# A change to a kernel

A Trainium2 kernel in raw Bass. Each change is traced through the code before it is run; then its result is given, and at the end why.

## The inputs

From the reference program:

~~~python
kernel_name = 'mk_xattn_ffn_d1_seqx_r4_2eec75'
~~~

The reference program's inputs, by name, type and shape:

~~~text
x: float32 [32, 128, 512]
ctx_2048: float32 [32, 128, 512]
L0_xattn_Wq: float32 [128, 128]
L0_xattn_bq: float32 [128]
L0_xattn_Wk: float32 [128, 128]
L0_xattn_bk: float32 [128]
L0_xattn_Wv: float32 [128, 128]
L0_xattn_bv: float32 [128]
L0_xattn_Wo: float32 [128, 128]
L0_xattn_bo: float32 [128]
L0_ffn_w_gate: float32 [2048, 512]
L0_ffn_w_up: float32 [2048, 512]
L0_ffn_w_down: float32 [512, 2048]
~~~

## The kernel

This version passes the check below. Parts that the changes do not touch are left out, as marked.

~~~python
import numpy as np
import concourse.bass as bass
from concourse import mybir
from contextlib import ExitStack
F32 = mybir.dt.float32
BF16 = mybir.dt.bfloat16
ALU = mybir.AluOpType
ACT = mybir.ActivationFunctionType
AXX = mybir.AxisListType.X
B, CH, T = 32, 128, 512
NH, DH = 8, 16
ROPE = DH // 2
INTER = 2048
HC, IC = T // 128, INTER // 128
KC = T // 128
LN_EPS, Q_EPS = 1e-5, 1e-5
ROUND = 12582912.0
SCALE = float(DH) ** -0.5
Q_TERMS = (0, 0, 1, 1, 0, 2)
K_TERMS = (0, 1, 0, 1, 2, 0)
STACK = len(Q_TERMS) * DH
RING = ["y1", "y2", "y3", "xqT", "gate0", "up0", "gate1", "up1", "gate2", "up2", "gate3", "up3", "yT0", "yT1",
        "q", "qr", "k", "kr", "down", "zT0", "v", "zT1", "zT2", "zT3", "wo", "y0", "mT"]
NRING = 3
assert len(RING) % NRING == 0
STAGE_OF = {"xqT": "gateup", "q": "project", "qr": "project", "k": "project", "kr": "project", "v": "project",
            "mT": "maxima", "wo": "attend", "down": "down"}
LAG = {"load": -2, "project": -1, "maxima": 0, "attend": 1, "gateup": 2, "down": 3}
LOOP_FROM, LOOP_TO = 4, 30
def stage_of(name):
    if name in STAGE_OF:
        return STAGE_OF[name]
    return "gateup" if name[:2] in ("ga", "up", "zT") or name == "y0" else "down"
class Step:
    def __init__(self, t, parity):
        self.t, self.parity = t, parity
    def on(self, stage):
        return not isinstance(self.t, int) or 0 <= self.t - LAG[stage] < B
    def batch(self, stage):
        return self.t - LAG[stage]
    def slot(self, stage):
        return (self.parity - LAG[stage]) % 2
    def back(self, n=1):
        return Step(self.t - n, (self.parity - n) % 2)
    def uses(self, name):
        bank = RING.index(name) % NRING
        mine = [n for n in RING if RING.index(n) % NRING == bank]
        whole = lambda t: sum(Step(t, 0).on(stage_of(n)) for n in mine)
        here = sum(self.on(stage_of(n)) for n in mine[:mine.index(name)])
        if isinstance(self.t, int):
            return sum(whole(t) for t in range(-1, self.t)) + here
        return (self.t - LOOP_FROM) * len(mine) + (sum(whole(t) for t in range(-1, LOOP_FROM)) + here)
def run_steps(engine, step):
    for t in range(-2, LOOP_FROM):
        step(Step(t, t % 2))
    with engine.Fori(LOOP_FROM, LOOP_TO - 1, 2) as t:
        step(Step(t, LOOP_FROM % 2))
        step(Step(t + 1, (LOOP_FROM + 1) % 2))
    for t in range(LOOP_TO, B + LAG["down"]):
        step(Step(t, t % 2))
def wait(engine, sem, value):
    if not isinstance(value, int) or value > 0:
        engine.wait_ge(sem, value)
class Chain:
    def __init__(self, sem, per):
        self.sem, self.per, self.n, self.base = sem, per, 0, 0
    def start(self, batch):
        assert self.n in (0, self.per), (self.n, self.per)
        self.n, self.base = 0, batch * self.per
    def link(self, engine, ins, before_special=False):
        ins.then_inc(self.sem, 1)
        self.n += 1
        engine.wait_ge(self.sem, self.base + self.n)
        if before_special:
            engine.nop(nofuse=True)
def layer(nc, x, ctx_in, wq_t, wqr_t, wk_t, wkr_t, wv_t, wo_t, wo_pad, bq, bqr, bk, bkr, bv, bo,
          wg_t, wu_t, wd_t, cos_t, sin_t, had_t, eye_t, out):
    stack = ExitStack()
    with stack:
        def sb(name, shape, dt):
            return stack.enter_context(nc.sbuf_tensor(name, shape, dt))
        def sem(name):
            return stack.enter_context(nc.semaphore(name))
        region = [sb(f"region{i}", [128, 8192], F32) for i in range(3)]
        stacks = region[0][:, :].bitcast(BF16).rearrange("p (s w h n) -> p s w h n", s=2, w=2, h=NH)
        q_stack = [stacks[:, s, 0] for s in range(2)]
        k_stack = [stacks[:, s, 1] for s in range(2)]
# ... lines 88 to 95 left out
        wg = sb("wg", [128, HC, INTER], BF16)
        wu = sb("wu", [128, HC, INTER], BF16)
        wd = sb("wd", [128, IC, T], BF16)
        proj_w = {n: sb("w_" + n, [128, 128], F32) for n in ("q", "qr", "k", "kr", "v")}
        wo_c = sb("wo_c", [128, 128], F32)
        wo_g = [sb(f"wo_g{g}", [128, 128], F32) for g in range(2)]
        proj_b = {n: sb("b_" + n, [128, 1], F32) for n in ("q", "qr", "k", "kr", "v", "o")}
        cos_s = sb("cos_s", [128, T], F32)
        sin_s = sb("sin_s", [128, T], F32)
        had = sb("had", [128, 128], F32)
        eye = sb("eye", [128, 128], F32)
        eye_b = sb("eye_b", [128, 128], BF16)
        ones = sb("ones", [128, 128], F32)
        half_neg = sb("half_neg", [128, 1], F32)
        absum = sb("absum", [128, 3], F32)
        w_mean = sb("w_mean", [128, 3], F32)
        w_inv = sb("w_inv", [128, 3], F32)
        w_half = sb("w_half", [128, 2], F32)
        out_bias = sb("out_bias", [128, 1], F32)
        x_in = sb("x_in", [128, 2, T], F32)
        c_in = sb("c_in", [128, 2, T], F32)
        xn = sb("xn", [128, T], F32)
        x_res = sb("x_res", [128, T], F32)
        parts = sb("parts", [128, 3, 2, T], BF16)
        v_ext = sb("v_ext", [128, 2, KC * NH * 32], F32)
        v_ext = [v_ext[:, s, :].rearrange("p (c h e) -> p c h e", c=KC, h=NH) for s in range(2)]
        maxima = sb("maxima", [128, KC, NH], F32)
        neg_max = sb("neg_max", [NH, T], BF16)
# ... lines 124 to 145 left out
        sc3 = sb("sc3", [128, 8], F32)
        ring = [stack.enter_context(nc.psum_tensor(f"ring{i}", [128, 512], F32)) for i in range(NRING)]
        s1_even = stack.enter_context(nc.psum_tensor("s1_even", [128, 512], F32))
        s1_odd = stack.enter_context(nc.psum_tensor("s1_odd", [128, 512], F32))
        s2 = [stack.enter_context(nc.psum_tensor(f"s2_{i}", [128, 512], F32)) for i in range(2)]
        pv = stack.enter_context(nc.psum_tensor("pv", [128, 512], F32))
        def bank(name):
            return ring[RING.index(name) % NRING]
        def begin(s, name):
            n = RING.index(name) % NRING
            wait(nc.tensor, ring_free[n], s.uses(name) + (n == 0))
        def end(name, ins):
            ins.then_inc(ring_full[RING.index(name) % NRING], 1)
        def full(engine, s, name):
            if s.on(stage_of(name)):
                n = RING.index(name) % NRING
                engine.wait_ge(ring_full[n], s.uses(name) + 1)
        def free(name, ins):
            return ins.then_inc(ring_free[RING.index(name) % NRING], 1)
        def moved(engine, s, name):
            if s.on(stage_of(name)):
                n = RING.index(name) % NRING
                engine.wait_ge(ring_free[n], s.uses(name) + 1 + (n == 0))
        ring_full = [sem(f"ring_full{i}") for i in range(NRING)]
        ring_free = [sem(f"ring_free{i}") for i in range(NRING)]
        consts_in, w_in = sem("consts_in"), [sem(f"w_in{i}") for i in range(3)]
        abs_done, mean_mm, scale_done = sem("abs_done"), sem("mean_mm"), sem("scale_done")
        setup_dve, setup_act, setup_pool = sem("setup_dve"), sem("setup_act"), sem("setup_pool")
        ternary_a = sem("ternary_a")
        loaded = [sem(f"loaded{i}") for i in range(2)]
        res_loaded = sem("res_loaded")
        var1_done, rstd1_done, xn_done = sem("var1_done"), sem("rstd1_done"), sem("xn_done")
        turned = sem("turned")
        part1, rest_done, part2, part3 = sem("part1"), sem("rest_done"), sem("part2"), sem("part3")
        stacked = sem("stacked")
        even_full, even_max = sem("even_full"), sem("even_max")
        odd_full, odd_copied, odd_max = sem("odd_full"), sem("odd_copied"), sem("odd_max")
        fold_chain = Chain(sem("fold_chain"), 12)
        max_stacked = sem("max_stacked")
        s2_full, exp_done, pv_done, attn_done = sem("s2_full"), sem("exp_done"), sem("pv_done"), sem("attn_done")
# ... lines 186 to 188 left out
        factor_done, rounded = sem("factor_done"), sem("rounded")
        yq_done, stored = sem("yq_done"), sem("stored")
        norm1_chain = Chain(sem("norm1_chain"), 2)
        attn_chain = Chain(sem("attn_chain"), 6)
        norm2_chain = Chain(sem("norm2_chain"), 10)
        quant_chain = Chain(sem("quant_chain"), 3)
        had8_steps = sem("had8_steps")
        N_CONST = 18
        block = stack.enter_context(nc.Block())
        @block.sync
        def _(sp):
            for dst, src in ((eye, eye_t), (had, had_t), (cos_s, cos_t), (sin_s, sin_t), (wo_c, wo_t),
                             (wo_g[0], wo_pad[0]), (wo_g[1], wo_pad[1]),
                             (proj_w["q"], wq_t), (proj_w["qr"], wqr_t), (proj_w["k"], wk_t),
                             (proj_w["kr"], wkr_t), (proj_w["v"], wv_t)):
                sp.dma_start(dst[:, :], src).then_inc(consts_in, 16)
            for n, src in (("q", bq), ("qr", bqr), ("k", bk), ("kr", bkr), ("v", bv), ("o", bo)):
                sp.dma_start(proj_b[n][:, :], src).then_inc(consts_in, 16)
            for i, (src, n) in enumerate(((wg_t, HC), (wu_t, HC), (wd_t, IC))):
                v = src.rearrange("(c p) n -> p c n", p=128)
                dst = region[i][:, :].rearrange("p (c n) -> p c n", c=n)
                sp.dma_start(dst, v).then_inc(w_in[i], 16)
            def step(s):
                if s.on("attend"):
                    a = s.batch("attend")
                    moved(sp, s.back(), "wo")
                    sp.nop(nofuse=True)
                    sp.dma_start(x_res[:, :], x[a]).then_inc(res_loaded, 16)
                if s.on("project"):
                    b, k = s.batch("project"), s.slot("project")
                    sp.wait_ge(part3, b + 1)
                    sp.nop(nofuse=True)
                    wait(sp, s2_full, 32 * (b - 1))
                    sp.nop(nofuse=True)
                    for w, (terms, dst) in enumerate(((Q_TERMS, q_stack[k]), (K_TERMS, k_stack[k]))):
                        for r, part in enumerate(terms):
                            sp.dma_start(dst[DH * r:DH * (r + 1), :, :], parts[:, part, w, :]) \
                              .then_inc(stacked, 16)
                if s.on("maxima"):
                    moved(sp, s, "mT")
                    sp.nop(nofuse=True)
                    sp.dma_start(q_stack[s.slot("maxima")][STACK:STACK + 1, :, :], neg_max[:, :]) \
                      .then_inc(max_stacked, 16)
                if s.on("down"):
                    d = s.batch("down")
                    moved(sp, s, "down")
                    sp.nop(nofuse=True)
                    sp.dma_start(out[d], o_sb[:, :]).then_inc(stored, 16)
                if s.on("load"):
                    b, k = s.batch("load"), s.slot("load")
                    wait(sp, xn_done, b - 1)
                    sp.nop(nofuse=True)
                    moved(sp, s.back(1), "v")
                    sp.nop(nofuse=True)
                    sp.dma_start(x_in[:, k, :], x[b]).then_inc(loaded[k], 16)
                    sp.dma_start(c_in[:, k, :], ctx_in[b]).then_inc(loaded[k], 16)
            sp.wait_ge(setup_dve, 1)
            run_steps(sp, step)
            sp.wait_ge(stored, 16 * B)
        @block.tensor
        def _(pe):
            pe.wait_ge(consts_in, 16 * N_CONST)
            pe.wait_ge(setup_pool, 1)
            pe.wait_ge(abs_done, 3)
            pe.matmul(ring[0][:, 0:3], ones[:, :], absum[:, :], start=True, stop=True)
            pe.matmul(ring[0][:, 4:5], wo_c[:, :], proj_b["v"][:, :], start=True, stop=True,
                      skip_group_check=True).then_inc(mean_mm, 1)
            def project(s, name):
                if not s.on("project"):
                    return
                b, k = s.batch("project"), s.slot("project")
                begin(s, name)
                if name == "q":
                    pe.wait_ge(xn_done, b + 1)
                if name == "k":
                    pe.wait_ge(loaded[k], 16 * (b - k) + 32)
                src = xn[:, :] if name in ("q", "qr") else c_in[:, k, :]
                if name == "v":
                    for c in range(KC):
                        last = pe.matmul(bank("v")[:, 128 * c:128 * (c + 1)], src[:, 128 * c:128 * (c + 1)],
                                         proj_w["v"][:, :], start=True, stop=True, skip_group_check=True)
                else:
                    last = pe.matmul(bank(name)[:, :], proj_w[name][:, :], src, start=True, stop=True)
                end(name, last)
            def score_max(s, i):
# ... lines 274 to 278 left out
                c = i % KC
                wait(pe, even_max, 16 * b + i)
                pe.matmul(s1_even[:, :], q_stack[k][0:STACK, 2 * (i // KC), 128 * c:128 * (c + 1)],
                          k_stack[k][0:STACK, 2 * (i // KC), :], start=True, stop=True).then_inc(even_full, 1)
                wait(pe, odd_copied, 16 * b + i)
                pe.matmul(s1_odd[:, :], q_stack[k][0:STACK, 2 * (i // KC) + 1, 128 * c:128 * (c + 1)],
                          k_stack[k][0:STACK, 2 * (i // KC) + 1, :], start=True, stop=True).then_inc(odd_full, 1)
            def max_transpose(s):
                if not s.on("maxima"):
                    return
                begin(s, "mT")
                pe.wait_ge(even_max, 16 * (s.batch("maxima") + 1))
                pe.wait_ge(odd_max, 4 * (s.batch("maxima") + 1))
                for c in range(KC):
                    last = pe.transpose(bank("mT")[0:NH, 128 * c:128 * (c + 1)], maxima[:, c, :], eye[:, :])
                end("mT", last)
            def scores(s, u, i0, i1):
# ... lines 296 to 300 left out
                for i in range(i0, i1):
                    h, c, n = 4 * (u // KC) + i, u % KC, 4 * u + i
                    wait(pe, exp_done, 32 * b + n - 1)
                    pe.matmul(s2[n % 2][:, :], k_stack[k][0:STACK + 1, h, 128 * c:128 * (c + 1)],
                              q_stack[k][0:STACK + 1, h, :], start=True, stop=True).then_inc(s2_full, 1)
            def weigh(s, u):
                if not s.on("attend"):
# ... lines 308 to 312 left out
                if c == 0:
                    wait(pe, attn_done, 2 * b + g)
                pe.wait_ge(exp_done, 32 * b + 4 * (u + 1))
                for i in range(4):
                    last = pe.matmul(pv[32 * i:32 * (i + 1), :], v_ext[k][:, c, 4 * g + i, :],
                                     probs[:, (4 * u + i) % 8, :], start=(c == 0), stop=(c == KC - 1))
                last.then_inc(pv_done, 1)
            def attn_out(s):
                if not s.on("attend"):
                    return
                begin(s, "wo")
                pe.wait_ge(attn_done, 2 * (s.batch("attend") + 1))
                for g in range(2):
                    last = pe.matmul(bank("wo")[:, :], wo_g[g][:, :], attn[:, g, :], start=(g == 0), stop=(g == 1))
                end("wo", last)
# ... lines 328 to 356 left out
            def hadamard(s, j):
                if not s.on("down" if j else "gateup"):
                    return
                begin(s, f"y{j}")
                moved(pe, s.back() if j else s, f"zT{j}")
                for c in range(4):
                    o = 512 * j + 128 * c
                    last = pe.matmul(bank(f"y{j}")[:, 128 * c:128 * (c + 1)], zT[:, o:o + 128], had[:, :],
                                     start=True, stop=True, skip_group_check=True)
                end(f"y{j}", last)
# ... lines 367 to 376 left out
            def down(s, c0, c1):
# ... lines 378 to 385 left out
                if c1 == IC:
                    end("down", last)
            def step(s):
                hadamard(s, 1)
                hadamard(s, 2)
# ... lines 391 to 445 left out
                project(s, "v")
                z_transpose(s, 1)
                score_max(s, 14)
                z_transpose(s, 2)
                score_max(s, 15)
                z_transpose(s, 3)
                attn_out(s)
                hadamard(s, 0)
                max_transpose(s)
            run_steps(pe, step)
        @block.scalar
        def _(act):
            for i, junk in enumerate((wg, wu, wd)):
                act.wait_ge(w_in[i], 16)
                act.activation(junk[:, :, :].rearrange("p c n -> p (c n)"), region[i][:, :], ACT.Abs,
                               accum_out=absum[:, i:i + 1]).then_inc(abs_done, 1)
            act.wait_ge(scale_done, 1)
            for i in range(3):
                act.activation(region[i][:, :], region[i][:, :], ACT.Copy, bias=ROUND, scale=w_inv[:, i:i + 1]) \
                   .then_inc(ternary_a, 1)
            def exps(s, u, i0=0, i1=4):
                if not s.on("attend"):
                    return
                b = s.batch("attend")
                if i0 == 0:
                    wait(act, pv_done, 8 * b + u - 1)
                for i in range(i0, i1):
                    n = 4 * u + i
                    act.wait_ge(s2_full, 32 * b + n + 1)
                    act.activation(probs[:, n % 8, :], s2[n % 2][:, :], ACT.Exp, scale=SCALE).then_inc(exp_done, 1)
            def copy_out(s, name, dst, src):
                full(act, s, name)
                free(name, act.activation(dst, src, ACT.Copy))
            def xqT_out(s):
                if s.on("gateup"):
                    copy_out(s, "xqT", xqT[:, :, :].rearrange("p c n -> p (c n)"),
                             bank("xqT")[:, :].bitcast(BF16)[:, 0:T])
            def zT_out(s, j):
                if s.on("gateup"):
                    if j == 0:
                        full(act, s, "y3")
                    copy_out(s, f"zT{j}", zT[:, 512 * j:512 * (j + 1)], bank(f"zT{j}")[:, :])
            def tanh(s, j):
                if not s.on("gateup"):
                    return
                f = s.batch("gateup")
                full(act, s, f"gate{j}")
                moved(act, s if j >= 2 else s.back(), f"up{(j + 2) % 4}")
                k = s.slot("gateup")
                act.activation(th[:, j % 2, :], bank(f"gate{j}")[:, :], ACT.Tanh,
                               scale=half_gate[:, k:k + 1]).then_inc(tanh_done, 1)
            def odd_copy(s, i):
                if not s.on("maxima"):
                    return
                b = s.batch("maxima")
                if i % KC == 0:
                    wait(act, odd_max, 4 * b + i // KC - 1)
                act.wait_ge(odd_full, 16 * b + i + 1)
                act.activation(fold[:, (i // KC) % 2, i % KC, :], s1_odd[:, :], ACT.Copy).then_inc(odd_copied, 1)
            def round_y(s, j):
                if not s.on("down"):
                    return
                act.wait_ge(factor_done, s.batch("down") + 1)
                half = ys[:, 1024 * j:1024 * (j + 1)]
                act.activation(half, half, ACT.Copy, bias=ROUND, scale=sc3[:, 3:4]).then_inc(rounded, 1)
            def y_out(s, j):
                if s.on("down" if j else "gateup"):
                    if j == 0:
                        wait(act, yq_done, 2 * s.batch("gateup"))
                    copy_out(s, f"y{j}", ys[:, 512 * j:512 * (j + 1)], bank(f"y{j}")[:, :])
            def yT_out(s, j):
                if not s.on("down"):
                    return
                if j == 0:
                    full(act, s.back(), "down")
                copy_out(s, f"yT{j}", yqT[:, 8 * j:8 * (j + 1), :].rearrange("p c n -> p (c n)"),
                         bank(f"yT{j}")[:, :].bitcast(BF16))
            def first_part(s):
                if not s.on("project"):
                    return
                b = s.batch("project")
                act.wait_ge(turned, b + 1)
                wait(act, stacked, 192 * b)
                act.activation(parts[:, 0, :, :].rearrange("p w n -> p (w n)"), rope_a, ACT.Copy).then_inc(part1, 1)
            def second_part(s):
                if not s.on("project"):
                    return
                act.wait_ge(rest_done, s.batch("project") + 1)
                act.activation(parts[:, 1, :, :].rearrange("p w n -> p (w n)"), rope_b, ACT.Copy).then_inc(part2, 1)
            def v_out(s):
                if not s.on("project"):
                    return
                b, k = s.batch("project"), s.slot("project")
                wait(act, pv_done, 8 * (b - 1))
                full(act, s, "v")
                free("v", act.activation(v_ext[k][:, :, :, 0:DH],
                                     bank("v")[:, :].rearrange("p (c h e) -> p c h e", c=KC, h=NH), ACT.Copy))
            def max_out(s):
                if not s.on("maxima"):
                    return
                full(act, s, "mT")
                wait(act, max_stacked, 16 * s.batch("maxima"))
                free("mT", act.activation(neg_max[:, :], bank("mT")[0:NH, :], ACT.Copy, scale=-1.0))
            def step(s):
                y_out(s, 1)
                y_out(s, 2)
                y_out(s, 3)
                exps(s, 0, 0, 2)
                odd_copy(s, 0)
                xqT_out(s)
                exps(s, 0, 2, 4)
                tanh(s, 0)
                exps(s, 1, 0, 2)
                odd_copy(s, 1)
                exps(s, 1, 2, 4)
                tanh(s, 1)
                odd_copy(s, 2)
                exps(s, 2, 0, 2)
                round_y(s, 0)
                round_y(s, 1)
                exps(s, 2, 2, 4)
                tanh(s, 2)
                odd_copy(s, 3)
                exps(s, 3, 0, 2)
                odd_copy(s, 4)
                exps(s, 3, 2, 4)
                tanh(s, 3)
                exps(s, 4, 0, 2)
                odd_copy(s, 5)
                exps(s, 4, 2, 4)
                yT_out(s, 0)
                odd_copy(s, 6)
                yT_out(s, 1)
                exps(s, 5, 0, 2)
                odd_copy(s, 7)
                exps(s, 5, 2, 4)
                odd_copy(s, 8)
                exps(s, 6, 0, 2)
                odd_copy(s, 9)
                exps(s, 6, 2, 4)
                odd_copy(s, 10)
                first_part(s)
                exps(s, 7, 0, 2)
                odd_copy(s, 11)
                exps(s, 7, 2, 4)
                odd_copy(s, 12)
                second_part(s)
                odd_copy(s, 13)
                zT_out(s, 0)
                v_out(s)
                zT_out(s, 1)
                odd_copy(s, 14)
                zT_out(s, 2)
                odd_copy(s, 15)
                zT_out(s, 3)
                y_out(s, 0)
                max_out(s)
            act.wait_ge(setup_dve, 1)
            run_steps(act, step)
        @block.vector
        def _(dve):
            dve.wait_ge(consts_in, 16 * N_CONST)
            dve.tensor_copy(eye_b[:, :], eye[:, :])
            setup = Chain(sem("setup_chain"), 9)
            setup.start(0)
            dve.wait_ge(mean_mm, 1)
            setup.link(dve, dve.tensor_scalar(w_mean[:, :], ring[0][:, 0:3], 1.0 / (INTER * T), Q_EPS,
                                              ALU.mult, ALU.max))
            dve.tensor_tensor(out_bias[:, :], ring[0][:, 4:5], proj_b["o"][:, :], ALU.add).then_inc(ring_free[0], 1)
            dve.reciprocal(w_inv[:, :], w_mean[:, :]).then_inc(scale_done, 1)
            setup.link(dve, dve.tensor_scalar(w_half[:, 0:1], w_mean[:, 0:1], 0.5, None, ALU.mult))
            setup.link(dve, dve.tensor_scalar(w_half[:, 1:2], w_half[:, 0:1], w_mean[:, 1:2], INTER ** -0.5,
                                              ALU.mult, ALU.mult))
            for i, w in enumerate((wg, wu, wd)):
                dve.wait_ge(ternary_a, i + 1)
                setup.link(dve, dve.tensor_scalar(region[i][:, :], region[i][:, :], ROUND - 1, ROUND + 1,
                                                  ALU.max, ALU.min))
                setup.link(dve, dve.tensor_scalar(w[:, :, :].rearrange("p c n -> p (c n)"), region[i][:, :],
                                                  ROUND, None, ALU.subtract))
            for k in range(2):
                last = dve.memset(k_stack[k][STACK:STACK + 1, :, :], 1.0)
                last = dve.memset(v_ext[k][:, :, :, DH:2 * DH], 1.0)
            last.then_inc(setup_dve, 1)
            def norm1_stats(s):
                if not s.on("project"):
                    return
                b, k = s.batch("project"), s.slot("project")
                norm1_chain.start(b)
                dve.wait_ge(loaded[k], 16 * (b - k) + 32)
                norm1_chain.link(dve, dve.bn_stats(st1[:, :], x_in[:, k, :]), before_special=True)
                norm1_chain.link(dve, dve.bn_aggr(mv1[:, :], st1[:, :]))
                dve.tensor_scalar(ve1[:, :], mv1[:, 1:2], LN_EPS, None, ALU.add).then_inc(var1_done, 1)
            def norm1_apply(s):
                if not s.on("project"):
                    return
                b, k = s.batch("project"), s.slot("project")
                dve.wait_ge(rstd1_done, b + 1)
                full(dve, s.back(), "qr")
                dve.tensor_scalar(xn[:, :], x_in[:, k, :], mv1[:, 0:1], rs1[:, 0:1],
                                  ALU.subtract, ALU.mult).then_inc(xn_done, 1)
            def rope(s, name):
                if not s.on("project"):
                    return
                b = s.batch("project")
                if name == "q":
                    wait(dve, part3, b)
                w = T * (name[0] == "k")
                dst, table = (rope_b, sin_s) if name.endswith("r") else (rope_a, cos_s)
                full(dve, s, name)
                free(name, dve.scalar_tensor_tensor(dst[:, w:w + T], bank(name)[:, :], proj_b[name][:, :],
                                                    table[:, :], ALU.add, ALU.mult))
            def turn(s):
                if not s.on("project"):
                    return
                moved(dve, s, "kr")
                dve.tensor_tensor(rope_a, rope_a, rope_b, ALU.add).then_inc(turned, 1)
            def reduce_even(s, i):
                if not s.on("maxima"):
                    return
                b = s.batch("maxima")
                if i == 0:
                    full(dve, s.back(), "mT")
                    fold_chain.start(b)
                h = 2 * (i // KC)
                dve.wait_ge(even_full, 16 * b + i + 1)
                dve.reduce_max(maxima[:, i % KC, h:h + 1], s1_even[:, :], AXX).then_inc(even_max, 1)
            def fold_odd(s, g):
                if not s.on("maxima"):
                    return
                b = s.batch("maxima")
                dve.wait_ge(odd_copied, 16 * b + KC * (g + 1))
                f = fold[:, g % 2, :, :]
                n = T
                while n > 64:
                    n //= 2
                    fold_chain.link(dve, dve.tensor_tensor(f[:, :, 0:n], f[:, :, 0:n], f[:, :, n:2 * n], ALU.max))
                dve.reduce_max(maxima[:, :, 2 * g + 1], f[:, :, 0:n], AXX).then_inc(odd_max, 1)
            def normalise(s, g):
                if not s.on("attend"):
                    return
                b = s.batch("attend")
                if g == 0:
                    attn_chain.start(b)
                    full(dve, s.back(), "wo")
                dve.wait_ge(pv_done, 8 * b + 4 * (g + 1))
                link = lambda ins: attn_chain.link(dve, ins)
                link(dve.transpose(turned_pv[:, :], pv[:, :]))
                blocks = turned_pv[:, :].rearrange("p (n e) -> p n e", e=32)
                link(dve.reciprocal(inv_sum[:, :], blocks[:, :, DH]))
                link(dve.tensor_tensor(blocks[:, :, 0:DH], blocks[:, :, 0:DH],
                                       inv_sum[:, :].unsqueeze(2).to_broadcast([128, 16, DH]), ALU.mult))
                dve.transpose(attn[:, g, :], turned_pv[:, :]).then_inc(attn_done, 1)
            def residual_norm_quant(s):
# ... lines 699 to 710 left out
                link(dve.bn_aggr(mv2[:, :], st2[:, :]))
                dve.tensor_scalar(ve2[:, :], mv2[:, 1:2], LN_EPS, None, ALU.add).then_inc(var2_done, 1)
                link(dve.tensor_scalar(centred[:, :], h, mv2[:, 0:1], None, ALU.subtract))
                link(dve.tensor_reduce(sc2[:, 0:1], centred[:, :], AXX, ALU.max, apply_absolute_value=True))
# ... lines 715 to 724 left out
            def glu(s, j):
                if not s.on("gateup"):
                    return
                f = s.batch("gateup")
                if j == 0:
                    moved(dve, s.back(), "zT3")
                dve.wait_ge(tanh_done, 4 * f + j + 1)
                free(f"gate{j}", dve.scalar_tensor_tensor(th[:, j % 2, :], th[:, j % 2, :], 1.0,
                                                          bank(f"gate{j}")[:, :], ALU.add, ALU.mult))
                full(dve, s, f"up{j}")
                moved(dve, s, f"gate{j}")
                free(f"up{j}", dve.tensor_tensor(z[:, 512 * j:512 * (j + 1)], th[:, j % 2, :],
                                                 bank(f"up{j}")[:, :], ALU.mult))
# ... lines 738 to 751 left out
            def clip_y(s, j):
                if not s.on("down"):
                    return
                dve.wait_ge(rounded, 2 * s.batch("down") + j + 1)
                dve.tensor_scalar(yq[:, 1024 * j:1024 * (j + 1)], ys[:, 1024 * j:1024 * (j + 1)],
                                  ROUND + 127, ROUND, ALU.min, ALU.subtract).then_inc(yq_done, 1)
            def final(s):
                if not s.on("down"):
                    return
                d, k = s.batch("down"), s.slot("down")
                full(dve, s, "down")
                wait(dve, stored, 16 * d)
                free("down", dve.scalar_tensor_tensor(o_sb[:, :], bank("down")[:, :], sc3[:, 4:5], h_res[:, k, :],
                                                      ALU.mult, ALU.add))
            def step(s):
                quantise(s)
                reduce_even(s, 0)
                glu(s, 0)
                reduce_even(s, 1)
                norm1_stats(s)
                glu(s, 1)
                reduce_even(s, 2)
                norm1_apply(s)
                clip_y(s, 0)
                clip_y(s, 1)
                reduce_even(s, 3)
                glu(s, 2)
                fold_odd(s, 0)
                reduce_even(s, 4)
                glu(s, 3)
                reduce_even(s, 5)
                normalise(s, 0)
                reduce_even(s, 6)
                rope(s, "q")
                reduce_even(s, 7)
                fold_odd(s, 1)
                rope(s, "qr")
                reduce_even(s, 8)
                rope(s, "k")
                reduce_even(s, 9)
                rope(s, "kr")
                turn(s)
                reduce_even(s, 10)
                reduce_even(s, 11)
                fold_odd(s, 2)
                reduce_even(s, 12)
                final(s)
                normalise(s, 1)
                reduce_even(s, 13)
                reduce_even(s, 14)
                reduce_even(s, 15)
                fold_odd(s, 3)
                residual_norm_quant(s)
            run_steps(dve, step)
        @block.gpsimd
        def _(pool):
            pool.memset(ones[:, :], 1.0).then_inc(setup_pool, 1)
            pool.memset(half_neg[:, :], -0.5).then_inc(setup_pool, 1)
            pool.wait_ge(setup_pool, 2)
            def rstd1(s):
                if s.on("project"):
                    b = s.batch("project")
                    pool.wait_ge(var1_done, b + 1)
                    wait(pool, xn_done, b)
                    pool.tensor_tensor(rs1[:, :], ve1[:, :], half_neg[:, :], ALU.pow).then_inc(rstd1_done, 1)
            def rstd2(s):
                if s.on("attend"):
                    b = s.batch("attend")
                    pool.wait_ge(var2_done, b + 1)
                    wait(pool, xq_done, b)
                    pool.tensor_tensor(rs2[:, :], ve2[:, :], half_neg[:, :], ALU.pow).then_inc(rstd2_done, 1)
            def butterfly(s, stage, half):
                src, dst = ((z, z_tmp), (z_tmp, z))[stage % 2]
                d = 128 << stage
                lo, hi = (1024 * half, 1024 * (half + 1)) if stage < 3 else (0, INTER)
                a = src[:, lo:hi].rearrange("p (g two n) -> p g two n", two=2, n=d)
                o = dst[:, lo:hi].rearrange("p (g two n) -> p g two n", two=2, n=d)
                if stage == 3:
                    return pool.tensor_tensor(o[:, :, half, :], a[:, :, 0, :], a[:, :, 1, :],
                                              ALU.subtract if half else ALU.add)
                pool.tensor_tensor(o[:, :, 0, :], a[:, :, 0, :], a[:, :, 1, :], ALU.add)
                return pool.tensor_tensor(o[:, :, 1, :], a[:, :, 0, :], a[:, :, 1, :], ALU.subtract)
            def hadamard_half(s, half):
                if not s.on("gateup"):
                    return
                f = s.batch("gateup")
                moved(pool, s, f"up{2 * half + 1}")
                for stage in range(3):
                    butterfly(s, stage, half).then_inc(had8_steps, 1)
                    pool.wait_ge(had8_steps, 6 * f + 3 * half + stage + 1)
            def hadamard_last(s, half):
                if s.on("gateup"):
                    butterfly(s, 3, half).then_inc(had16_done, 1)
            def rest(s):
                if not s.on("project"):
                    return
                pool.wait_ge(part1, s.batch("project") + 1)
                pool.tensor_tensor(rope_b, rope_a, parts[:, 0, :, :].rearrange("p w n -> p (w n)"),
                                   ALU.subtract).then_inc(rest_done, 1)
            def third_part(s):
                if not s.on("project"):
                    return
                pool.wait_ge(part2, s.batch("project") + 1)
                pool.tensor_tensor(parts[:, 2, :, :].rearrange("p w n -> p (w n)"), rope_b,
                                   parts[:, 1, :, :].rearrange("p w n -> p (w n)"), ALU.subtract).then_inc(part3, 1)
            def step(s):
                rstd1(s)
                hadamard_half(s, 0)
                hadamard_half(s, 1)
                hadamard_last(s, 0)
                hadamard_last(s, 1)
                rest(s)
                third_part(s)
                rstd2(s)
            run_steps(pool, step)
def _layout(inputs):
    f = lambda n: np.ascontiguousarray(np.asarray(inputs[n]))
    rows = np.array([DH * h + d for d in range(DH) for h in range(NH)])
    half = ROPE // 2
    turn = [d + half if d < half else d - half if d < ROPE else d for d in range(DH)]
    turned = np.array([DH * h + turn[d] for d in range(DH) for h in range(NH)])
    theta = (np.float32(1.0) / np.float32(10000.0) ** (np.arange(0, ROPE, 2, dtype=np.float32) / np.float32(ROPE)))
    angle = np.arange(T, dtype=np.float32)[None, :] * theta.astype(np.float32)[:, None]
    cos_t, sin_t = np.ones((CH, T), np.float32), np.zeros((CH, T), np.float32)
    for d in range(ROPE):
        cos_t[NH * d:NH * (d + 1)] = np.cos(angle[d % half])
        sin_t[NH * d:NH * (d + 1)] = np.sin(angle[d % half]) * np.float32(-1.0 if d < half else 1.0)
    had = np.array([[(-1.0) ** bin(i & j).count("1") for j in range(128)] for i in range(128)], np.float32)
    col = lambda a: np.ascontiguousarray(a.reshape(-1, 1))
# ... lines 881 to 894 left out
def kernel(**inputs):
# ... lines 896 to 901 left out
    for name, a in _layout(inputs).items():
        a = _np.ascontiguousarray(a)
        arrays[f"in_{name}"] = a
        args.append(nc.dram_tensor(f"in_{name}", a.shape, _mybir.dt.from_np(a.dtype), kind="ExternalInput").ap())
    args.append(nc.dram_tensor("out_0", (B, CH, T), _mybir.dt.float32, kind="ExternalOutput").ap())
# ... lines 907 to 910 left out
~~~

## The check

Each version is built for the chip and then run in the instruction-level simulator with its race detector on. The run must end, and the outputs must be finite and agree with the reference within bounds. A version can fail by a data race, a semaphore race, a deadlock, NaN or inf, wrong values, a read of memory that it has not written, or a refusal by the build. The simulator fills memory that was never written with NaN and refuses most reads of bytes that still belong to an earlier tile.

## Change 1, to the kernel above

~~~diff
--- before.py
+++ after.py
@@ -22,6 +22,8 @@
 RING = ["y1", "y2", "y3", "xqT", "gate0", "up0", "gate1", "up1", "gate2", "up2", "gate3", "up3", "yT0", "yT1",
         "q", "qr", "k", "kr", "down", "zT0", "v", "zT1", "zT2", "zT3", "wo", "y0", "mT"]
 NRING = 3
+PIECES = (2, 2, 8)
+UPTO = [sum(PIECES[:i]) for i in range(4)]
 assert len(RING) % NRING == 0
 STAGE_OF = {"xqT": "gateup", "q": "project", "qr": "project", "k": "project", "kr": "project", "v": "project",
             "mT": "maxima", "wo": "attend", "down": "down"}
@@ -50,8 +52,10 @@
         if isinstance(self.t, int):
             return sum(whole(t) for t in range(-1, self.t)) + here
         return (self.t - LOOP_FROM) * len(mine) + (sum(whole(t) for t in range(-1, LOOP_FROM)) + here)
-def run_steps(engine, step):
+def run_steps(engine, step, before):
     for t in range(-2, LOOP_FROM):
+        if t in before:
+            before[t]()
         step(Step(t, t % 2))
     with engine.Fori(LOOP_FROM, LOOP_TO - 1, 2) as t:
         step(Step(t, LOOP_FROM % 2))
@@ -107,7 +111,7 @@
         eye_b = sb("eye_b", [128, 128], BF16)
         ones = sb("ones", [128, 128], F32)
         half_neg = sb("half_neg", [128, 1], F32)
-        absum = sb("absum", [128, 3], F32)
+        absum = sb("absum", [128, sum(PIECES)], F32)
         w_mean = sb("w_mean", [128, 3], F32)
         w_inv = sb("w_inv", [128, 3], F32)
         w_half = sb("w_half", [128, 2], F32)
@@ -152,8 +156,7 @@
         def bank(name):
             return ring[RING.index(name) % NRING]
         def begin(s, name):
-            n = RING.index(name) % NRING
-            wait(nc.tensor, ring_free[n], s.uses(name) + (n == 0))
+            wait(nc.tensor, ring_free[RING.index(name) % NRING], s.uses(name))
         def end(name, ins):
             ins.then_inc(ring_full[RING.index(name) % NRING], 1)
         def full(engine, s, name):
@@ -165,13 +168,15 @@
         def moved(engine, s, name):
             if s.on(stage_of(name)):
                 n = RING.index(name) % NRING
-                engine.wait_ge(ring_free[n], s.uses(name) + 1 + (n == 0))
+                engine.wait_ge(ring_free[n], s.uses(name) + 1)
         ring_full = [sem(f"ring_full{i}") for i in range(NRING)]
         ring_free = [sem(f"ring_free{i}") for i in range(NRING)]
-        consts_in, w_in = sem("consts_in"), [sem(f"w_in{i}") for i in range(3)]
+        consts_in = sem("consts_in")
+        w_in = [[sem(f"w_in{i}_{h}") for h in range(2)] for i in range(3)]
         abs_done, mean_mm, scale_done = sem("abs_done"), sem("mean_mm"), sem("scale_done")
-        setup_dve, setup_act, setup_pool = sem("setup_dve"), sem("setup_act"), sem("setup_pool")
-        ternary_a = sem("ternary_a")
+        setup_pool = sem("setup_pool")
+        w_rounded, ternary = sem("w_rounded"), sem("ternary")
+        ones_set = sem("ones_set")
         loaded = [sem(f"loaded{i}") for i in range(2)]
         res_loaded = sem("res_loaded")
         var1_done, rstd1_done, xn_done = sem("var1_done"), sem("rstd1_done"), sem("xn_done")
@@ -195,8 +200,24 @@
         had8_steps = sem("had8_steps")
         N_CONST = 18
         block = stack.enter_context(nc.Block())
+        staging, weights = (region[0], region[1], region[1]), (wg, wu, wd)
+        def piece(i, j, w):
+            n = 8192 // PIECES[i]
+            return w[:, n * j:n * (j + 1)]
+        def flat(w):
+            return w[:, :, :].rearrange("p c n -> p (c n)")
+        def piece_in(engine, i, j):
+            engine.wait_ge(w_in[i][2 * j // PIECES[i]], 16)
         @block.sync
         def _(sp):
+            def load_half(i, h):
+                src, n = ((wg_t, HC), (wu_t, HC), (wd_t, IC))[i]
+                v = src.rearrange("(c p) n -> p c n", p=128)
+                dst = staging[i][:, :].rearrange("p (c n) -> p c n", c=n)
+                half = slice(h * n // 2, (h + 1) * n // 2)
+                sp.dma_start(dst[:, half, :], v[:, half, :]).then_inc(w_in[i][h], 16)
+            for h in range(2):
+                load_half(0, h)
             for dst, src in ((eye, eye_t), (had, had_t), (cos_s, cos_t), (sin_s, sin_t), (wo_c, wo_t),
                              (wo_g[0], wo_pad[0]), (wo_g[1], wo_pad[1]),
                              (proj_w["q"], wq_t), (proj_w["qr"], wqr_t), (proj_w["k"], wk_t),
@@ -204,10 +225,6 @@
                 sp.dma_start(dst[:, :], src).then_inc(consts_in, 16)
             for n, src in (("q", bq), ("qr", bqr), ("k", bk), ("kr", bkr), ("v", bv), ("o", bo)):
                 sp.dma_start(proj_b[n][:, :], src).then_inc(consts_in, 16)
-            for i, (src, n) in enumerate(((wg_t, HC), (wu_t, HC), (wd_t, IC))):
-                v = src.rearrange("(c p) n -> p c n", p=128)
-                dst = region[i][:, :].rearrange("p (c n) -> p c n", c=n)
-                sp.dma_start(dst, v).then_inc(w_in[i], 16)
             def step(s):
                 if s.on("attend"):
                     a = s.batch("attend")
@@ -242,16 +259,32 @@
                     sp.nop(nofuse=True)
                     sp.dma_start(x_in[:, k, :], x[b]).then_inc(loaded[k], 16)
                     sp.dma_start(c_in[:, k, :], ctx_in[b]).then_inc(loaded[k], 16)
-            sp.wait_ge(setup_dve, 1)
-            run_steps(sp, step)
+            def load_up():
+                for h in range(2):
+                    load_half(1, h)
+                sp.wait_ge(ones_set, 1)
+            def load_down():
+                for h in range(2):
+                    sp.wait_ge(ternary, UPTO[1] + h + 1)
+                    sp.nop(nofuse=True)
+                    load_half(2, h)
+            run_steps(sp, step, {-1: load_up, 0: load_down})
             sp.wait_ge(stored, 16 * B)
         @block.tensor
         def _(pe):
+            def weight_sum(i):
+                pe.wait_ge(abs_done, UPTO[i + 1])
+                for j in range(PIECES[i]):
+                    last = pe.matmul(pv[:, i:i + 1], ones[:, :], absum[:, UPTO[i] + j:UPTO[i] + j + 1],
+                                     start=(j == 0), stop=(j == PIECES[i] - 1), skip_group_check=True)
+                last.then_inc(mean_mm, 1)
+            def down_sum():
+                weight_sum(2)
+                pe.wait_ge(scale_done, 3)
+            pe.wait_ge(setup_pool, 1)
+            weight_sum(0)
             pe.wait_ge(consts_in, 16 * N_CONST)
-            pe.wait_ge(setup_pool, 1)
-            pe.wait_ge(abs_done, 3)
-            pe.matmul(ring[0][:, 0:3], ones[:, :], absum[:, :], start=True, stop=True)
-            pe.matmul(ring[0][:, 4:5], wo_c[:, :], proj_b["v"][:, :], start=True, stop=True,
+            pe.matmul(pv[:, 4:5], wo_c[:, :], proj_b["v"][:, :], start=True, stop=True,
                       skip_group_check=True).then_inc(mean_mm, 1)
             def project(s, name):
                 if not s.on("project"):
@@ -452,17 +485,30 @@
                 attn_out(s)
                 hadamard(s, 0)
                 max_transpose(s)
-            run_steps(pe, step)
+            run_steps(pe, step, {0: lambda: weight_sum(1), 1: down_sum,
+                                 2: lambda: pe.wait_ge(ternary, UPTO[2]),
+                                 3: lambda: pe.wait_ge(ternary, UPTO[3])})
         @block.scalar
         def _(act):
-            for i, junk in enumerate((wg, wu, wd)):
-                act.wait_ge(w_in[i], 16)
-                act.activation(junk[:, :, :].rearrange("p c n -> p (c n)"), region[i][:, :], ACT.Abs,
-                               accum_out=absum[:, i:i + 1]).then_inc(abs_done, 1)
-            act.wait_ge(scale_done, 1)
-            for i in range(3):
-                act.activation(region[i][:, :], region[i][:, :], ACT.Copy, bias=ROUND, scale=w_inv[:, i:i + 1]) \
-                   .then_inc(ternary_a, 1)
+            def abs_piece(i, j):
+                piece_in(act, i, j)
+                act.activation(piece(i, j, flat(weights[i])), piece(i, j, staging[i]), ACT.Abs,
+                               accum_out=absum[:, UPTO[i] + j:UPTO[i] + j + 1]).then_inc(abs_done, 1)
+            def round_piece(i, j):
+                if j == 0:
+                    act.wait_ge(scale_done, i + 1)
+                w = piece(i, j, staging[i])
+                act.activation(w, w, ACT.Copy, bias=ROUND, scale=w_inv[:, i:i + 1]).then_inc(w_rounded, 1)
+            def matrix(i):
+                for j in range(PIECES[i]):
+                    abs_piece(i, j)
+                for j in range(PIECES[i]):
+                    round_piece(i, j)
+            def down_weights(s, j):
+                if isinstance(s.t, int) and s.t == 0:
+                    abs_piece(2, j)
+                if isinstance(s.t, int) and s.t == 1:
+                    round_piece(2, j)
             def exps(s, u, i0=0, i1=4):
                 if not s.on("attend"):
                     return
@@ -570,62 +616,82 @@
                 odd_copy(s, 4)
                 exps(s, 3, 2, 4)
                 tanh(s, 3)
+                down_weights(s, 0)
                 exps(s, 4, 0, 2)
                 odd_copy(s, 5)
                 exps(s, 4, 2, 4)
                 yT_out(s, 0)
                 odd_copy(s, 6)
+                down_weights(s, 1)
                 yT_out(s, 1)
                 exps(s, 5, 0, 2)
                 odd_copy(s, 7)
+                down_weights(s, 2)
                 exps(s, 5, 2, 4)
                 odd_copy(s, 8)
+                down_weights(s, 3)
                 exps(s, 6, 0, 2)
                 odd_copy(s, 9)
+                down_weights(s, 4)
                 exps(s, 6, 2, 4)
                 odd_copy(s, 10)
                 first_part(s)
                 exps(s, 7, 0, 2)
                 odd_copy(s, 11)
+                down_weights(s, 5)
                 exps(s, 7, 2, 4)
                 odd_copy(s, 12)
                 second_part(s)
                 odd_copy(s, 13)
+                down_weights(s, 6)
                 zT_out(s, 0)
                 v_out(s)
                 zT_out(s, 1)
                 odd_copy(s, 14)
+                down_weights(s, 7)
                 zT_out(s, 2)
                 odd_copy(s, 15)
                 zT_out(s, 3)
                 y_out(s, 0)
                 max_out(s)
-            act.wait_ge(setup_dve, 1)
-            run_steps(act, step)
+            run_steps(act, step, {-2: lambda: matrix(0), 0: lambda: matrix(1)})
         @block.vector
         def _(dve):
+            def scale(i):
+                dve.wait_ge(mean_mm, (1, 3, 4)[i])
+                setup.link(dve, dve.tensor_scalar(w_mean[:, i:i + 1], pv[:, i:i + 1], 1.0 / (INTER * T), Q_EPS,
+                                                  ALU.mult, ALU.max))
+                dve.reciprocal(w_inv[:, i:i + 1], w_mean[:, i:i + 1]).then_inc(scale_done, 1)
+                if i == 1:
+                    setup.link(dve, dve.tensor_scalar(w_half[:, 0:1], w_mean[:, 0:1], 0.5, None, ALU.mult))
+                    setup.link(dve, dve.tensor_scalar(w_half[:, 1:2], w_half[:, 0:1], w_mean[:, 1:2], INTER ** -0.5,
+                                                      ALU.mult, ALU.mult))
+            def clip_piece(i, j):
+                dve.wait_ge(w_rounded, UPTO[i] + j + 1)
+                w = piece(i, j, staging[i])
+                setup.link(dve, dve.tensor_scalar(w, w, ROUND - 1, ROUND + 1, ALU.max, ALU.min))
+                dve.tensor_scalar(piece(i, j, flat(weights[i])), w, ROUND, None, ALU.subtract).then_inc(ternary, 1)
+            def gate_up_weights():
+                for j in range(PIECES[0]):
+                    clip_piece(0, j)
+                dve.wait_ge(ternary, UPTO[1])
+                for k in range(2):
+                    dve.memset(v_ext[k][:, :, :, DH:2 * DH], 1.0)
+                    last = dve.memset(k_stack[k][STACK:STACK + 1, :, :], 1.0)
+                last.then_inc(ones_set, 1)
+                scale(1)
+                for j in range(PIECES[1]):
+                    clip_piece(1, j)
+            def down_weights(s, j):
+                if isinstance(s.t, int) and s.t == 1:
+                    clip_piece(2, j)
+            setup = Chain(sem("setup_chain"), 5 + UPTO[3])
+            setup.start(0)
+            scale(0)
             dve.wait_ge(consts_in, 16 * N_CONST)
             dve.tensor_copy(eye_b[:, :], eye[:, :])
-            setup = Chain(sem("setup_chain"), 9)
-            setup.start(0)
-            dve.wait_ge(mean_mm, 1)
-            setup.link(dve, dve.tensor_scalar(w_mean[:, :], ring[0][:, 0:3], 1.0 / (INTER * T), Q_EPS,
-                                              ALU.mult, ALU.max))
-            dve.tensor_tensor(out_bias[:, :], ring[0][:, 4:5], proj_b["o"][:, :], ALU.add).then_inc(ring_free[0], 1)
-            dve.reciprocal(w_inv[:, :], w_mean[:, :]).then_inc(scale_done, 1)
-            setup.link(dve, dve.tensor_scalar(w_half[:, 0:1], w_mean[:, 0:1], 0.5, None, ALU.mult))
-            setup.link(dve, dve.tensor_scalar(w_half[:, 1:2], w_half[:, 0:1], w_mean[:, 1:2], INTER ** -0.5,
-                                              ALU.mult, ALU.mult))
-            for i, w in enumerate((wg, wu, wd)):
-                dve.wait_ge(ternary_a, i + 1)
-                setup.link(dve, dve.tensor_scalar(region[i][:, :], region[i][:, :], ROUND - 1, ROUND + 1,
-                                                  ALU.max, ALU.min))
-                setup.link(dve, dve.tensor_scalar(w[:, :, :].rearrange("p c n -> p (c n)"), region[i][:, :],
-                                                  ROUND, None, ALU.subtract))
-            for k in range(2):
-                last = dve.memset(k_stack[k][STACK:STACK + 1, :, :], 1.0)
-                last = dve.memset(v_ext[k][:, :, :, DH:2 * DH], 1.0)
-            last.then_inc(setup_dve, 1)
+            dve.wait_ge(mean_mm, 2)
+            dve.tensor_tensor(out_bias[:, :], pv[:, 4:5], proj_b["o"][:, :], ALU.add)
             def norm1_stats(s):
                 if not s.on("project"):
                     return
@@ -780,29 +846,38 @@
                 reduce_even(s, 4)
                 glu(s, 3)
                 reduce_even(s, 5)
+                down_weights(s, 0)
                 normalise(s, 0)
                 reduce_even(s, 6)
+                down_weights(s, 1)
                 rope(s, "q")
                 reduce_even(s, 7)
+                down_weights(s, 2)
                 fold_odd(s, 1)
                 rope(s, "qr")
                 reduce_even(s, 8)
+                down_weights(s, 3)
                 rope(s, "k")
                 reduce_even(s, 9)
+                down_weights(s, 4)
                 rope(s, "kr")
                 turn(s)
                 reduce_even(s, 10)
                 reduce_even(s, 11)
+                down_weights(s, 5)
                 fold_odd(s, 2)
                 reduce_even(s, 12)
                 final(s)
+                down_weights(s, 6)
+                down_weights(s, 7)
                 normalise(s, 1)
                 reduce_even(s, 13)
                 reduce_even(s, 14)
                 reduce_even(s, 15)
                 fold_odd(s, 3)
                 residual_norm_quant(s)
-            run_steps(dve, step)
+            run_steps(dve, step, {0: gate_up_weights, 1: lambda: scale(2),
+                                  2: lambda: dve.wait_ge(ternary, UPTO[3])})
         @block.gpsimd
         def _(pool):
             pool.memset(ones[:, :], 1.0).then_inc(setup_pool, 1)
@@ -863,7 +938,7 @@
                 rest(s)
                 third_part(s)
                 rstd2(s)
-            run_steps(pool, step)
+            run_steps(pool, step, {})
 def _layout(inputs):
     f = lambda n: np.ascontiguousarray(np.asarray(inputs[n]))
     rows = np.array([DH * h + d for d in range(DH) for h in range(NH)])
~~~

### Trace

1. Diff in order.
 - `PIECES = (2, 2, 8)`, so `UPTO` = [0, 2, 4, 12].
 - `run_steps` gains `before` hooks, run ahead of steps -2..3.
 - `absum` becomes [128, 12].
 - `begin` and `moved` lose the `n == 0` offset.
 - Semaphores: `w_in` becomes 3x2; `w_rounded`, `ternary`, `ones_set` are new; `setup_dve`, `setup_act`, `ternary_a` go.
 - Staging is region[0], region[1], region[1].
 - SP: gate halves first, then constants; `load_up` before step -1, `load_down` before step 0.
 - PE: `weight_sum(i)` and the bias product go to `pv` instead of ring[0]; hooks before steps 0..3.
 - ACT: `matrix(0)` before -2, `matrix(1)` before 0, eight `down_weights` calls per step, active at t = 0 (abs) and t = 1 (round).
 - DVE: `scale`, `clip_piece`, `gate_up_weights`; `down_weights` active at t = 1.
 - Pool: an empty dict.

2. Ring offset. The old extra count came from the DVE increment of `ring_free[0]` at `out_bias`. That increment is removed, and ring[0] is no longer used in setup. First use of bank 0: `s.uses` = 0 and `wait` skips it. Both sides changed together, so the counts agree.

3. Start-up. SP issues the gate halves, each with its own semaphore. `piece_in` picks `2 * j // PIECES[i]`: j = 0, 1 gives 0, 1 for two pieces; j = 0..7 gives 0,0,0,0,1,1,1,1 for eight. Each waits 16 from exactly one DMA. ACT's two abs pieces bring `abs_done` to 2, PE `weight_sum(0)` waits 2, `mean_mm` = 1, DVE `scale(0)` waits 1, `scale_done` = 1, and ACT rounds to `w_rounded` = 2. This runs.

4. Does anything order the bias matmul after DVE's read of `pv[:, 0:1]`? PE increments `mean_mm` to 1, waits only for `consts_in` 288, then writes `pv[:, 4:5]`. DVE, released at `mean_mm` 1, reads `pv[:, 0:1]` in the same bank. The columns are disjoint, but the Trainium skill's PSUM page says two engines on one bank and quadrant collide whatever the address. No wait separates them. Whether they overlap depends on when the constants arrive, so this fault is possible and stays open.

5. Later uses of `pv`. `weight_sum(1)` waits `abs_done` 4, made by ACT after its step -1, whose `first_part` waits `turned`, issued by DVE after the `out_bias` read. `weight_sum(2)` needs `abs_done` 12, after ACT's `scale_done` 2, itself after DVE's read of column 1. `down_sum` then waits `scale_done` 3 before step 1's `weigh`. These are ordered. `mean_mm` reaches 1, 2, 3, 4 and the waits (1, 3, 4) and 2 fit.

6. SP stops at `ones_set` before step -1; can DVE reach it? SP's step -2 has already loaded batch 0. DVE step -1 needs `loaded[0]`, `rstd1_done` and PE's projections, none of which needs a later SP action. `gate_up_weights` clips the gate pieces, waits `ternary` 2, and only then memsets rows in region[0] and increments `ones_set`. SP's stack DMAs come after that, so region[0] is not overwritten early. The ones in `v_ext` reach PE through the same SP wait and `stacked`.

7. Up and down matrices. `load_up` issues its DMAs ahead of the `ones_set` wait, so ACT's `matrix(1)` can run: `abs_done` 4, `mean_mm` 3, `scale_done` 2, `w_rounded` 4, `ternary` 4. `load_down` waits `ternary` 3, then 4; each down half is 8 x 512 = 4096 columns, the size of the up piece whose reader made that increment. Which other buffers live in region[1] is in lines 88 to 95, left out.

8. Step t = 0: ACT's eight `abs_piece(2, j)` need only `w_in[2]`, issued before SP's step 0. DVE has no down work there, since `down_weights` acts only at t == 1. `abs_done` reaches 12 and the step completes.

9. Step t = 1, where ACT and DVE both take part. Maxima batch b = 1, so `even_max`, `odd_full` and `odd_copied` start at 16. `clip_piece(2, j)` waits `w_rounded` 4 + j + 1. Each j is compared in both orders.
 - j = 0: ACT rounds after `odd_copy(4)`; DVE clips after `reduce_even(5)`. `score_max(4)` wants `even_max` 20, present after `reduce_even(3)`.
 - j = 1: ACT after `odd_copy(6)`; DVE after `reduce_even(6)`. `score_max(6)` wants 22, present after `reduce_even(5)`. ACT's `exps(4)` does not need `normalise(0)`; its `pv_done` wait is 3.
 - j = 2, 3, 4: ACT after `odd_copy(7)`, (8), (9); DVE after `reduce_even(7)`, (8), (9). Score n wants the reduction n - 1, already issued. `exps(6)` wants `pv_done` 5, whose `weigh(4)` wants `attn_done` 1, from `normalise(0)`, issued after j = 0.
 - j = 5: ACT after `odd_copy(11)` and `first_part`; DVE after `turn` and `reduce_even(11)`. Satisfied.

10. j = 6: ACT rounds after `odd_copy(13)`, which waits `odd_full` 16 + 14 = 30. PE's `score_max(13)` waits `even_max` 29. DVE issues `reduce_even(12)`, giving 29, before `down_weights(s, 6)`. This piece passes and `w_rounded` becomes 11.

11. j = 7: DVE issues `down_weights(s, 7)` immediately after piece 6 and waits `w_rounded` 12. `normalise(s, 1)` and `reduce_even(s, 13)` stand behind it. On ACT the order is `down_weights(s, 6)`, `zT_out(s, 0)` (off), `v_out(s)`, `zT_out(s, 1)` (off), `odd_copy(s, 14)`, `down_weights(s, 7)`. Can `odd_copy(14)` run first? It waits `odd_full` 16 + 14 + 1 = 31. That increment is on PE's odd matmul in `score_max(14)`, which follows in PE order `wait(pe, even_max, 16 * b + i)` = 30. `even_max` stands at 29; the thirtieth increment is `reduce_even(13)`, behind DVE's wait.

12. Could another increment break the circle? `even_max` is incremented only in `reduce_even`, `odd_full` only in `score_max`, and `w_rounded` only in `round_piece`. Counted from zero, `w_rounded` is 2 + 2 + 7 = 11 with piece 7 outstanding, so no surplus exists. The left-out lines of `score_max` precede the printed waits and could not remove them. The cycle is DVE (`w_rounded` 12) -> ACT (`odd_full` 31) -> PE (`even_max` 30) -> DVE.

13. Remaining places: the waits on `ternary` 4 and 12 before steps 2 and 3 are never reached by DVE, which stops inside step 1. The setup `Chain` base stays 0 and its links count one by one, so they add no fault.

14. Weighing. The shared `pv` bank in step 4 is unordered, but it needs an overlap in time and touches different columns, so it is only possible. The cycle at t = 1 holds on every schedule. The forecast is that the run should stop in step 1, with DVE waiting for the eighth rounded down piece.

Verdict before the run: it deadlocks (chance of passing: 3 in 100).

### Result

The version failed with a data race.

~~~text
PsumBankConflict: PSUM bank conflict (core 0): DVE READ(pv) and the earlier PE WRITE(pv) both use PSUM bank 7, partitions 0-31, and nothing orders them: the earlier instruction is PE instruction #3 and engine DVE is only synchronized with PE instructions through #2.
Prior Instruction I-403 :  PE Matmult wait:S[consts_in]>=288 out=[dt.float32@pv_set+4:[[512, 128], [1, 1]]] in=[dt.float32@b_v_set:[[1, 128], [1, 1]], dt.float32@wo_c_set:[[128, 128], [1, 128]]] start_tensor_calc=True stop_tensor_calc=True tile_size=(128, 128) tile_position=(0, 0)  update:S[mean_mm]++1
Current Instruction I-5084 : DVE TensorScalarPtr wait:S[mean_mm]>=1 out=[dt.float32@w_mean_set:[[3, 128], [1, 1]]] in=[dt.float32@pv_set:[[512, 128], [1, 1]], 0.00000095367431640625, 0.00001] op0=AluOpType.mult reverse0=False op1=AluOpType.max reverse1=False apply_transpose=False is_tensor_scalar_addr=False is_scalar_tensor_tensor=False is_tensor_tensor_scan=False negate_second_output=False  update:S[setup_chain]++1
~~~

## Trying a fix

Step 4: PE instruction #3, the `pv[:, 4:5]` product, meets DVE's `pv` read released at `mean_mm` 1 (bank 7). PE needs `scale_done` 1, behind that read. Steps 11 and 12's cycle also needs curing: piece 7's clip must follow `reduce_even(s, 13)`.

~~~diff
--- before.py
+++ after.py
@@ -284,4 +284,5 @@
             pe.wait_ge(setup_pool, 1)
             weight_sum(0)
+            pe.wait_ge(scale_done, 1)
             pe.wait_ge(consts_in, 16 * N_CONST)
             pe.matmul(pv[:, 4:5], wo_c[:, :], proj_b["v"][:, :], start=True, stop=True,
@@ -870,7 +871,7 @@
                 final(s)
                 down_weights(s, 6)
-                down_weights(s, 7)
                 normalise(s, 1)
                 reduce_even(s, 13)
+                down_weights(s, 7)
                 reduce_even(s, 14)
                 reduce_even(s, 15)
~~~

`scale_done` 1 comes from the reciprocal, issued after DVE waited for its `pv` read, and `scale(0)` needs only `mean_mm` 1, so no circle arises. With `reduce_even(s, 13)` first, `even_max` reaches 30 and ACT can round piece 7; the chain total stays 17. The remaining risk is left-out layout: buffers in region[1], and `v_ext` ones written beside `v_out` in disjoint columns. A pass is likely. Chance of passing: 77 in 100.

The patched version passed the check.

The run confirms that the two hunks together pass, not on a chip; neither hunk was run alone, so no run shows that the second hunk was needed. The patch cures the race: PE now waits for DVE's read. It gives up the overlap of the bias product with `scale(0)`, and DVE clips the last down piece later in its program order. Making `scale(0)` wait for `mean_mm` 2 would also order the pair, but would hold the gate scale for the constants.

## Why change 1 failed

In the kernel before the change both setup matmuls shared ring[0], but `mean_mm` was incremented only by the second, so DVE's wait for 1 covered both.

The deciding rule is in the Trainium skill's PSUM page: access is guarded by bank and quadrant, not by address, so disjoint columns still conflict.

The fault could appear on a chip. If the two accesses overlap, the page gives a `PSUM_COLLISION` error and possibly wrong read data; without overlap there is no collision. No chip run is shown.

The trace in hindsight. Step 4 found the exact pair and quoted the bank rule, but left it open with "Whether they overlap depends on when the constants arrive". Step 14 then ranked it as "only possible", below the cycle. That assumed that the check needs a timed overlap. The race detector asks whether anything orders the accesses, and step 4 had already written "No wait separates them". Both instructions run in setup, before step 1 begins, so this fault had to be met first. Step 14's mention of different columns as a mitigation also contradicts the rule quoted in step 4. Step 13 misplaces the waits on `ternary`: 4 before step 2 and 12 before step 3 are PE's, while DVE waits for 12 before step 2; this does not affect either fault.

The deadlock of steps 11 and 12 follows from the printed lines, though the failing run stopped earlier and never tested it. The patched version does not have it: `down_weights(s, 7)` now follows `reduce_even(s, 13)`, so `score_max(14)` can run before DVE waits for the eighth rounding.

To carry over. When matmuls that shared one completion increment are split into separately signalled ones in one PSUM bank, check that each later TensorE write to that bank and quadrant either is covered by the reader's wait or itself waits for the reader, whatever the columns. When two faults are found, treat an unordered pair whose accesses both run ahead of a cycle as met before it, because a race detector needs no overlap in time.
